# A change to a kernel

A Trainium2 kernel in raw Bass. Each change is traced through the code before it is run; then its result is given, and at the end why.

## The inputs

From the reference program:

~~~python
kernel_name = 'mk_macaron_d1_jaxref_r8_bf0d4b'
_drawn_inputs = setup_inputs
def setup_inputs(seed: int=0):
    np.random.seed(seed)
    _w = jnp.asarray
    def _L0_attn_setup():
        import jax, jax.numpy as jnp
        import numpy as np
        DIM = 128
        HEADS = 16
        HEAD_DIM = 64
        WINDOW = 64
        key = jax.random.key(seed)
        ks = jax.random.split(key, 9)
        s = lambda fan_in: 1.0 / np.sqrt(fan_in)
        x = jax.random.normal(ks[0], (2, 256, DIM), dtype=jnp.float32)
        W1 = jax.random.uniform(ks[1], (DIM, DIM), jnp.float32, -s(DIM), s(DIM))
        b1 = jax.random.uniform(ks[2], (DIM,), jnp.float32, -s(DIM), s(DIM))
        W2 = jax.random.uniform(ks[3], (DIM, DIM), jnp.float32, -s(DIM), s(DIM))
        b2 = jax.random.uniform(ks[4], (DIM,), jnp.float32, -s(DIM), s(DIM))
        Wg = jax.random.uniform(ks[5], (3 * HEADS * HEAD_DIM, DIM), jnp.float32, -s(DIM), s(DIM))
        bg = jax.random.uniform(ks[6], (3 * HEADS * HEAD_DIM,), jnp.float32, -s(DIM), s(DIM))
        Wo = jax.random.uniform(ks[7], (DIM, HEADS * HEAD_DIM), jnp.float32, -s(HEADS * HEAD_DIM), s(HEADS * HEAD_DIM))
        bo = jax.random.uniform(ks[8], (DIM,), jnp.float32, -s(HEADS * HEAD_DIM), s(HEADS * HEAD_DIM))
        return {'x': x, 'W1': W1, 'b1': b1, 'W2': W2, 'b2': b2, 'Wg': Wg, 'bg': bg, 'Wo': Wo, 'bo': bo}
    _L0_attn_in = _L0_attn_setup()
    def _L0_ffn_setup():
        import jax, jax.numpy as jnp
        import numpy as np
        DIM = 128
        HIDDEN = 384
        SCALE = 1.0 / 127.0
        def _dequant(w_int, dtype):
            return w_int.astype(dtype) * jnp.asarray(SCALE, dtype)
        key = jax.random.key(seed)
        k_x, k_g, k_u, k_d = jax.random.split(key, 4)
        x = jax.random.normal(k_x, (4, 256, DIM), dtype=jnp.float32)
        w_gate = jax.random.randint(k_g, (HIDDEN, DIM), -127, 128, dtype=jnp.int32)
        w_up = jax.random.randint(k_u, (HIDDEN, DIM), -127, 128, dtype=jnp.int32)
        w_down = jax.random.randint(k_d, (DIM, HIDDEN), -127, 128, dtype=jnp.int32)
        return {'x': x, 'w_gate': w_gate, 'w_up': w_up, 'w_down': w_down}
    _L0_ffn_in = _L0_ffn_setup()
    _d = {'L0_attn_x': _L0_attn_in['x'], 'L0_attn_W1': _L0_attn_in['W1'], 'L0_attn_b1': _L0_attn_in['b1'], 'L0_attn_W2': _L0_attn_in['W2'], 'L0_attn_b2': _L0_attn_in['b2'], 'L0_attn_Wg': _L0_attn_in['Wg'], 'L0_attn_bg': _L0_attn_in['bg'], 'L0_attn_Wo': _L0_attn_in['Wo'], 'L0_attn_bo': _L0_attn_in['bo'], 'L0_ffn_w_gate': _L0_ffn_in['w_gate'], 'L0_ffn_w_up': _L0_ffn_in['w_up'], 'L0_ffn_w_down': _L0_ffn_in['w_down']}
    _x0 = _d['L0_attn_x']
    _d['L0_attn_x'] = jax.random.normal(jax.random.fold_in(jax.random.key(seed), 1), (4, 1024, 128), dtype=_x0.dtype)
    del _x0
    return _d
def setup_inputs(seed=0):
    import zlib
    import numpy as np
    out = dict(_drawn_inputs(seed))
    spreads = {}
    factors = {'L0_attn_W1': 8.0,
     'L0_attn_b1': 8.0,
     'L0_attn_W2': 8.0,
     'L0_attn_b2': 8.0,
     'L0_attn_Wg': 8.0,
     'L0_attn_bg': 8.0,
     'L0_attn_Wo': 8.0,
     'L0_attn_bo': 8.0}
    for name, (base, spread) in spreads.items():
        noise = np.random.default_rng([zlib.crc32(name.encode()), seed]).standard_normal(out[name].shape)
        drawn = base * np.exp(spread * noise) if base else spread * noise
        out[name] = jnp.asarray(drawn.astype(out[name].dtype))
    for name, factor in factors.items():
        out[name] = (out[name] * factor).astype(out[name].dtype)
    return out
~~~

## The kernel

This version passes the check below. Parts that the changes do not touch are left out, as marked.

~~~python
from contextlib import ExitStack
import concourse.bass as bass
from concourse import mybir
F32 = mybir.dt.float32
F32R = mybir.dt.float32r
BF16 = mybir.dt.bfloat16
I32 = mybir.dt.int32
ALU = mybir.AluOpType
ACT = mybir.ActivationFunctionType
AX = mybir.AxisListType
P = 128
BANK = 512
MASKED = -3.0e38
EPS = 1e-5
class Tally:
    def __init__(self, sem, events, step=1):
        self.sem, self.events, self.step = sem, list(events), step
        self.per_pass = len(self.events) * step
    def after(self, event, turn):
        return (turn + 1) * self.per_pass + (self.events.index(event) + 1) * self.step
    def before(self, event, turn):
        return turn * self.per_pass + (self.events.index(event) + 1) * self.step
def macaron(nc, x, w1t, b1, w2t, b2, wqkvt, bqk, bv, wot, bo, wgatet, wupt, wdownt, out):
    TOK, D = x.shape
    BATCH, N = 4, TOK // 4
    DH, WINDOW = 64, 64
    PAIRS = wot.shape[0] // P
    TURNS = BATCH * PAIRS
    HID = wgatet.shape[1]
    HB = HID // P
    FS = 1.0 / 127.0
    CH = 512
    CHUNKS = TOK // CH
    CT = CH // P
    assert D == P and N == 1024 and CH == BANK
    STEPS = N // P
# ... lines 37 to 42 left out
    T_LAG, PV_LAG = 3, 5
    HEADS = "AB"
    SCORE = (0, 2)
    TRANSPOSED = (4, 5)
    ATTEND = 6
    MISC = 7
    ATTEND_AT = {5: 0, 7: 1, 1: 2, 3: 3}
    OUTPUTS = {6: "o0", 0: "o1", 2: "o2", 4: "o3"}
    JOBS = {1: "v0", 2: "k0", 3: "v1", 4: "k1", 5: "q0", 6: "q1"}
    FIRST = {"k0": 4, "k1": 5, "q0": 6, "q1": 3}
    JOB_ORDER = list(JOBS.values())
    T_BANK = {"ln1": 1, "ln2": 7}
    DOWN = 0
    WORK = 7
    hidden_keys = [(q * P + WINDOW, w) for q, w in zip(at_step, width)]
    EARLY = [lo >= BANK for lo, _ in hidden_keys]
    with ExitStack() as ctx:
        def sb(name, shape, dt=F32):
            return ctx.enter_context(nc.sbuf_tensor(name, shape, dt))
        def sem(name):
            return ctx.enter_context(nc.semaphore(name))
# ... lines 64 to 71 left out
        bo_row = sb("bo_row", [1, P])
        ones_row = sb("ones_row", [1, P])
        bo_all = sb("bo_all", [P, P])
        wo_sb = sb("wo_sb", [P, PAIRS, P])
# ... lines 76 to 78 left out
        h_sb = sb("h_sb", [P, TOK])
        probs = [sb(f"probs{c}", [P, 2, width[c]]) for c in range(STEPS)]
# ... lines 81 to 84 left out
        recips = sb("recips", [P, STEPS, 2])
        qt = [[sb(f"qt{r}{s}", [P, N], F32R) for s in range(2)] for r in range(2)]
        kt = [[sb(f"kt{r}{s}", [P, N], F32R) for s in range(2)] for r in range(2)]
        wq_sb = sb("wq_sb", [P, PAIRS * P])
        vs = [sb(f"vs{r}", [P, STEPS, P]) for r in range(2)]
        ends = {c: sb(f"ends{c}", [P, 2 * DH]) for c in range(STEPS) if shared[c]}
        vh = sb("vh", [P, STEPS - 1, P])
        attn = sb("attn", [P, STEPS // 2, 2 * P])
        hslot = [sb(f"hslot{r}", [P, N]) for r in range(2)]
        wslot = [sb(f"wslot{r}", [P, 3, P]) for r in range(2)]
        bslot = [sb(f"bslot{r}", [P, 2]) for r in range(2)]
        LNS = ["ln1", "ln2"]
        xn = {"ln1": [sb(f"xn_ln1{k}", [P, CT, D]) for k in range(2)], "ln2": [sb("xn_ln2", [P, CT, D])]}
# ... lines 98 to 100 left out
        veps = {ln: sb(f"veps_{ln}", [P, CT]) for ln in LNS}
        mhalf = sb("mhalf", [P, CT])
        xth = [sb(f"xth{k}", [P, 2, CH], F32R) for k in range(2)]
        gated = sb("gated", [P, HB, CH])
        hidden = [probst[k][:].rearrange("p t q -> p (t q)")[:, 0:HB * CH].rearrange("p (j n) -> p j n", j=HB) for k in range(2)]
        x2t = sb("x2t", [P, CH])
        y1 = sb("y1", [P, CH])
        iload = probs[1][:].rearrange("p h n -> p (h n)").bitcast(I32)
        bvx = vs[0]
        banks = ctx.enter_context(nc.psum_tensor("banks", [P, 8, BANK], F32))
        ints_loaded = sem("ints_loaded")
        x_loaded = [sem(f"x_loaded{k}") for k in range(3)]
        loaded = sem("loaded")
# ... lines 114 to 117 left out
        bq_scaled = sem("bq_scaled")
        bvx_ready = sem("bvx_ready")
        bo_done = sem("bo_done")
        stored = sem("stored")
        idle = sem("idle")
        table = sem("table")
        class Phase:
            pass
        def phase(name, lns):
            t = Phase()
            T = lambda n, ev, step=1: Tally(sem(f"{name}_{n}"), ev, step)
            t.stat = {ln: T(f"stat_{ln}", [f"{s}{k}" for s in "sa" for k in range(CT)]) for ln in lns}
            t.rstd = {ln: T(f"rstd_{ln}", ["e", "r"]) for ln in lns}
            t.norm = {ln: T(f"norm_{ln}", [f"n{k}" for k in range(CT)] if ln == "ln1" else ["n3"]) for ln in lns}
            t.tr = {ln: T(f"tr_{ln}", ["t"]) for ln in lns}
            t.copied = {ln: T(f"copied_{ln}", ["c"]) for ln in lns}
            t.xlo = T("xlo", ["l"])
            t.gu = T("gu", [f"g{j}" for j in range(HB)] + [f"u{j}" for j in range(HB)])
            t.silu = T("silu", [f"g{j}" for j in range(HB)])
            t.hid = T("hid", [f"h{j}" for j in range(HB)])
            t.down = T("down", ["d"])
            t.x1 = T("x1", ["x"])
            t.biased = T("biased", ["b"])
            t.m1 = T("m1", ["m"])
            t.y1 = T("y1", ["y"])
            t.m2 = T("m2", ["m"])
            t.h = T("h", ["h"])
            return t
        pa, pd = phase("a", LNS), phase("d", LNS[:1])
        T = lambda n, ev, step=1: Tally(sem(n), ev, step)
        by_head = [f"{c}{h}" for c in range(STEPS) for h in HEADS]
# ... lines 149 to 156 left out
        def taker(c, g):
            return int(g == 2) if c % 2 else g % 2
# ... lines 159 to 161 left out
        proj_qk = T("proj_qk", ["k0", "k1", "q0", "q1"])
# ... lines 163 to 166 left out
        wo_done = T("wo_done", ["o0", "o1", "o2", "o3"])
        wo_added = T("wo_added", ["o0", "o1", "o2", "o3"])
        halves = T("halves", HEADS, 16)
        slots = T("slots", ["h", "w", "q", "b"], 16)
        credits = {
            "sync": [slots, halves],
            "vector": [masked, maxed, inverted, taken[1], v_done, wo_added, qk_done],
            "scalar": [exped, taken[0], attn_out, qk_high],
            "tensor": [scored, turned, attended, proj_qk, proj_v, wo_done],
            "gpsimd": [normed],
        }
        for t in (pa, pd):
            credits["vector"] += [*t.stat.values(), t.xlo, t.hid, t.x1]
            credits["gpsimd"] += [*t.rstd.values(), t.norm["ln1"], t.biased]
            credits["tensor"] += [*t.tr.values(), t.gu, t.down, t.m1, t.m2]
            credits["scalar"] += [*t.copied.values(), t.silu, t.y1, t.h]
        credits["vector"] += [pa.norm["ln2"]]
        def done(eng, tally, event, t):
            if t >= 0:
                eng.wait_ge(tally.sem, tally.after(event, t))
        def chunk(t):
            return slice(t * CH, (t + 1) * CH)
        def give_credits(eng, name):
            for t in credits[name]:
                eng.sem_inc(t.sem, t.per_pass)
        def half(h):
            return slice(DH * h, DH * h + DH)
        def back(i, c, lag):
            return (i, c - lag) if c >= lag else (i - 1, c - lag + STEPS)
        def two_back(i, c):
            p = c // 2
            return (p - 2, i) if p >= 2 else (p + 2, i - 1)
        def last_pair(i, p):
            return (p - 1, i) if p else (STEPS // 2 - 1, i - 1)
        def job_turn(job, i):
            return i + 1 if job[0] in "kq" else i - 1 if job in ("o1", "o2", "o3") else i
        def runs(job, carry, more):
            return more if job[0] in "kq" else carry or job not in ("o1", "o2", "o3")
        block = ctx.enter_context(nc.Block())
        @block.sync
        def _(sp):
# ... lines 208 to 210 left out
            x_parts = [slice(0, CT), slice(CT, 2 * CT), slice(2 * CT, TOK // P)]
            sp.dma_start(resident[:, x_parts[0], :], x_src[:, x_parts[0], :]).then_inc(x_loaded[0], 16)
            for dst, src in ((iload[:, 0:HID], wgatet), (iload[:, HID:2 * HID], wupt),
                             (iload[:, 2 * HID:3 * HID].rearrange("p (j n) -> p j n", j=HB), wdownt.rearrange("(j p) n -> p j n", p=P))):
                sp.dma_start(dst, src).then_inc(ints_loaded, 16)
            for k in (1, 2):
                sp.dma_start(resident[:, x_parts[k], :], x_src[:, x_parts[k], :]).then_inc(x_loaded[k], 16)
            for dst, src in (
                (w1_sb[:], w1t), (w2_sb[:], w2t), (b1_sb[:], b1), (b2_sb[:], b2),
                (bqk_sb[:], bqk.rearrange("p (g t) -> p g t", t=2)), (bv_sb[:], bv),
                (wo_sb[:], wot.rearrange("(g p) n -> p g n", p=P)), (bo_row[:], bo), (wq_sb[:], wqkvt[:, 0:PAIRS * P]),
            ):
                sp.dma_start(dst, src).then_inc(loaded, 16)
            w_src = wqkvt.rearrange("p (t g n) -> p t g n", t=3, n=P)
            def load_slots(n, r):
                h_at = sp.snap((n // PAIRS) * N) if not isinstance(n, int) else 0
                g_at = sp.snap(n % PAIRS) if not isinstance(n, int) else n
                if not isinstance(n, int):
                    sp.wait_ge(proj_v.sem, proj_v.after("v1", n - 2))
                    sp.wait_ge(qk_done.sem, qk_done.after("q1", n - 2))
                if not (isinstance(n, int) and n == 0):
                    sp.wait_ge(slots.sem, slots.after("b", n - 1))
                sp.dma_start(hslot[r][:], h_sb[:, bass.ds(h_at, N)]).then_inc(slots.sem, 16)
                sp.dma_start(wslot[r][:, 1:3, :].unsqueeze(2), w_src[:, 1:3, bass.ds(g_at, 1), :]).then_inc(slots.sem, 16)
                sp.dma_start(wslot[r][:, 0:1, :], wq_sb[:].rearrange("p (g n) -> p g n", n=P)[:, bass.ds(g_at, 1), :]).then_inc(slots.sem, 16)
                sp.dma_start(bslot[r][:].unsqueeze(1), bqk_sb[:, bass.ds(g_at, 1), :]).then_inc(slots.sem, 16)
            sp.wait_ge(bq_scaled, 2)
            sp.wait_ge(pa.h.sem, pa.h.after("h", N // CH - 1))
            load_slots(0, 0)
            load_slots(1, 1)
            def value_halves(n, r):
                sp.wait_ge(v_done.sem, v_done.after("v1", n))
                sp.wait_ge(attended.sem, attended.after(STEPS // 2 - 1, n - 1))
                for h in range(2):
                    sp.dma_start(vh[half(h), :, half(h)], vs[r][0:DH, 1:STEPS, half(h)]).then_inc(halves.sem, 16)
            sp.wait_ge(zeroed, 1)
            sp.wait_ge(pa.h.sem, pa.h.after("h", CHUNKS - 1))
            with sp.Fori(0, TURNS // 2 - 1) as i:
                for r in range(2):
                    value_halves(i * 2 + r, r)
                    load_slots(i * 2 + 2 + r, r)
            for r in range(2):
                value_halves(TURNS - 2 + r, r)
            out_dst = out.rearrange("(k p) d -> p k d", p=P)
            with sp.Fori(0, CHUNKS) as t:
                at = sp.snap(t * CT)
                sp.wait_ge(pd.x1.sem, pd.x1.after("x", t))
                sp.dma_start(out_dst[:, bass.ds(at, CT), :], resident[:, bass.ds(at, CT), :]).then_inc(stored, 16)
            sp.wait_ge(stored, 16 * CHUNKS)
        @block.gpsimd
        def _(pool):
# ... lines 262 to 271 left out
            def rstd_of(ph, ln, t):
                done(pool, ph.stat[ln], f"a{CT - 1}", t)
                done(pool, ph.norm[ln], "n3", t - 3)
                pool.sem_inc(idle, 1)
                nc.gpsimd.tensor_scalar(veps[ln][:], mv[ln][t % 3][:, :, 1], EPS, None, ALU.add).then_inc(ph.rstd[ln].sem, 1)
                done(pool, ph.rstd[ln], "e", t)
                nc.gpsimd.tensor_tensor(rstd[ln][t % 3][:], veps[ln][:], mhalf[:], ALU.pow).then_inc(ph.rstd[ln].sem, 1)
            def layernorm(ph, t):
                done(pool, ph.rstd["ln1"], "r", t)
                done(pool, ph.tr["ln1"], "t", t - 2)
                pool.sem_inc(idle, 1)
                for k in range(CT):
                    nc.gpsimd.tensor_scalar(xn["ln1"][t % 2][:, k, :], xres[:, t * CH + k * D:t * CH + (k + 1) * D], mv["ln1"][t % 3][:, k, 0:1],
                                            rstd["ln1"][t % 3][:, k:k + 1], ALU.subtract, ALU.mult).then_inc(ph.norm["ln1"].sem, 1)
            def add_bias(t):
                if t == 0:
                    pool.wait_ge(bo_done, 2)
                done(pool, pa.norm["ln2"], "n3", t)
                here = xres[:, chunk(t)].rearrange("p (k d) -> p k d", d=D)
                nc.gpsimd.tensor_tensor(here, here, bo_all[:].unsqueeze(1).to_broadcast([P, CT, P]), ALU.add).then_inc(pa.biased.sem, 1)
            def feed_forward(ph):
                for t in range(3):
                    rstd_of(ph, "ln1", t)
                    if t < 2:
                        layernorm(ph, t)
                if ph is pa:
                    nc.gpsimd.memset(vh[:], 0.0).then_inc(zeroed, 1)
                for t in range(CHUNKS + 2):
                    if ph is pa and 0 <= t - 2 < CHUNKS:
                        rstd_of(pa, "ln2", t - 2)
                    if t + 2 < CHUNKS:
                        layernorm(ph, t + 2)
                    if ph is pa and 0 <= t - 2 < CHUNKS:
                        add_bias(t - 2)
                    if t + 3 < CHUNKS:
                        rstd_of(ph, "ln1", t + 3)
            feed_forward(pa)
            def normalise(c, i):
                pool.wait_ge(inverted.sem, inverted.after(c, i))
                pool.sem_inc(idle, 1)
                for h in range(2):
                    here = probs[c][:, h, 0:fulls[c] * P]
                    last = nc.gpsimd.tensor_scalar(here, here, recips[:, c, h:h + 1], None, ALU.mult)
                    if shared[c]:
                        last = nc.gpsimd.tensor_scalar(ends[c][:, half(h)], probs[c][:, h, fulls[c] * P:width[c]], recips[:, c, h:h + 1], None, ALU.mult)
                    last.then_inc(normed.sem, 1)
# ... lines 318 to 322 left out
        def _(act):
            give_credits(act, "scalar")
            def queries_keys(name, n, r, bank=MISC):
                kind, j = name[0], int(name[1])
                act.wait_ge(proj_qk.sem, proj_qk.after(name, n))
                nc.scalar.activation((qt if kind == "q" else kt)[r][0][:, j * BANK:(j + 1) * BANK], banks[:, bank, :], ACT.Identity,
                                     bias=bslot[r][:, 0:1] if kind == "q" else bslot[r][:, 1:2]).then_inc(qk_high.sem, 1)
            def copy_transposed(ph, ln, t):
                done(act, ph.tr[ln], "t", t)
                if ln == "ln1":
                    done(act, ph.gu, f"u{HB - 1}", t - 2)
                    nc.scalar.activation(xth[t % 2][:, 0, :], banks[:, T_BANK[ln], :], ACT.Copy).then_inc(ph.copied[ln].sem, 1)
                else:
                    done(act, ph.m1, "m", t - 1)
                    nc.scalar.activation(x2t[:], banks[:, T_BANK[ln], :], ACT.Copy).then_inc(ph.copied[ln].sem, 1)
            def silus(ph, t):
                for j in range(HB):
                    done(act, ph.gu, f"g{j}", t)
                    done(act, ph.hid, f"h{j}", t - 1)
                    nc.scalar.activation(gated[:, j, :], banks[:, 1 + j, :], ACT.Silu, scale=FS).then_inc(ph.silu.sem, 1)
            def inner(t):
                done(act, pa.m1, "m", t)
                done(act, pa.m2, "m", t - 1)
                nc.scalar.activation(y1[:], banks[:, T_BANK["ln2"], :], ACT.Silu, bias=b1_sb[:]).then_inc(pa.y1.sem, 1)
            def hidden_state(t):
                done(act, pa.m2, "m", t)
                nc.scalar.activation(h_sb[:, chunk(t)], banks[:, T_BANK["ln2"], :], ACT.Identity, bias=b2_sb[:]).then_inc(pa.h.sem, 1)
            def feed_forward(ph):
                if ph is pa:
                    copy_transposed(ph, "ln1", 0)
                for t in range(CHUNKS + 3):
                    if t < CHUNKS:
                        silus(ph, t)
                    if ph is pa and t == 0:
                        act.wait_ge(bo_done, 1)
                        nc.scalar.activation(bo_all[:], banks[:, WORK, 0:P], ACT.Copy).then_inc(bo_done, 1)
                    if ph is pa and 0 <= t - 3 < CHUNKS:
                        hidden_state(t - 3)
                    if t + 1 < CHUNKS:
                        copy_transposed(ph, "ln1", t + 1)
                    if ph is pa and 0 <= t - 2 < CHUNKS:
                        if t - 2 == CHUNKS - 1:
                            queries_keys("q0", 0, 0, FIRST["q0"])
                        copy_transposed(pa, "ln2", t - 2)
                        if t - 2 == CHUNKS - 2:
                            queries_keys("k0", 0, 0, FIRST["k0"])
                        if t - 2 == CHUNKS - 1:
                            queries_keys("q1", 0, 0, FIRST["q1"])
                        inner(t - 2)
                        if t - 2 == CHUNKS - 2:
                            queries_keys("k1", 0, 0, FIRST["k1"])
                        if t - 2 == CHUNKS - 1:
                            act.wait_ge(pa.y1.sem, pa.y1.after("y", t - 2))
                            nc.scalar.activation(spare[:], b1_sb[:], ACT.Exp, scale=0.0).then_inc(table, 1)
            feed_forward(pa)
            def exps(c, i):
                act.wait_ge(turned.sem, turned.after((c, groups[c] - 1), i - 1))
                for h in range(2):
                    act.wait_ge(maxed.sem, maxed.after(f"{c}{HEADS[h]}", i))
                    src = banks[:, SCORE[h]:SCORE[h] + 2, :].rearrange("p b n -> p (b n)")[:, 0:width[c]]
                    nc.scalar.activation(probs[c][:, h, :], src, ACT.Exp, bias=negmax[:, c, h:h + 1],
                                         accum_out=sums[:, c, h:h + 1]).then_inc(exped.sem, 1)
            def take(c, g, i):
                act.wait_ge(turned.sem, turned.after((c, g), i))
                act.wait_ge(attended.sem, attended.after(*two_back(i, c)))
                w = min(4, turns_in[c] - 4 * g)
                nc.scalar.activation(probst[c // 2 % 2][:, 4 * g:4 * g + w, c % 2 * P:(c % 2 + 1) * P],
                                     banks[:, TRANSPOSED[g % 2], 0:w * P].rearrange("p (t q) -> p t q", q=P), ACT.Copy).then_inc(taken[0].sem, 1)
            def attention_out(p, i):
                act.wait_ge(attended.sem, attended.after(p, i))
                act.wait_ge(wo_done.sem, wo_done.after(f"o{p}", i - 1))
                nc.scalar.activation(attn[:, p, :], banks[:, ATTEND, 0:2 * P], ACT.Copy).then_inc(attn_out.sem, 1)
            def step(c, i, r, carry=True, more=True):
                ti, tc = back(i, c, T_LAG)
                turning = carry or c >= T_LAG
                mine = [g for g in range(groups[tc]) if turning and taker(tc, g) == 0]
                for g in mine:
                    if g < 2:
                        take(tc, g, ti)
                exps(c, i)
                if c in ATTEND_AT and (carry or c >= PV_LAG):
                    for g in mine:
                        if g >= 2:
                            take(tc, g, ti)
                    attention_out(ATTEND_AT[c], i if c >= PV_LAG else i - 1)
                job = JOBS.get(c, "none")
                if job[0] in "kq" and runs(job, carry, more):
                    queries_keys(job, job_turn(job, i), 1 - r if job_turn(job, 0) else r)
                if c not in ATTEND_AT or not (carry or c >= PV_LAG):
                    for g in mine:
                        if g >= 2:
                            take(tc, g, ti)
            for c in range(STEPS):
                step(c, 0, 0, carry=False)
            with act.Fori(0, TURNS // 2 - 1) as i2:
                for c in range(STEPS):
                    step(c, i2 * 2 + 1, 1)
# ... lines 420 to 434 left out
        def _(dve):
# ... lines 436 to 439 left out
            def statistics(ph, ln, t):
                done(dve, ph.norm[ln], "n3", t - 3)
                if ln == "ln2":
                    done(dve, ph.x1, "x", t)
                for k in range(CT):
                    nc.vector.bn_stats(stats[ln][t % 2][:, k, :], xres[:, t * CH + k * D:t * CH + (k + 1) * D]).then_inc(ph.stat[ln].sem, 1)
                done(dve, ph.stat[ln], f"s{CT - 1}", t)
                for k in range(CT):
                    nc.vector.bn_aggr(mv[ln][t % 3][:, k, :], stats[ln][t % 2][:, k, :]).then_inc(ph.stat[ln].sem, 1)
            def layernorm2(t):
                done(dve, pa.tr["ln2"], "t", t - 1)
                done(dve, pa.rstd["ln2"], "r", t)
                for k in range(CT):
                    last = nc.vector.tensor_scalar(xn["ln2"][0][:, k, :], xres[:, t * CH + k * D:t * CH + (k + 1) * D], mv["ln2"][t % 3][:, k, 0:1],
                                                   rstd["ln2"][t % 3][:, k:k + 1], ALU.subtract, ALU.mult)
                last.then_inc(pa.norm["ln2"].sem, 1)
            def low(ph, t):
                done(dve, ph.copied["ln1"], "c", t)
                done(dve, ph.gu, f"u{HB - 1}", t - 2)
                nc.vector.tensor_tensor(xth[t % 2][:, 1, :], banks[:, T_BANK["ln1"], :], xth[t % 2][:, 0, :], ALU.subtract).then_inc(ph.xlo.sem, 1)
            def gate(ph, t):
                for j in range(HB):
                    done(dve, ph.silu, f"g{j}", t)
                    done(dve, ph.gu, f"u{j}", t)
                    done(dve, ph.down, "d", t - 2)
                    nc.vector.tensor_tensor(hidden[t % 2][:, j, :], gated[:, j, :], banks[:, 1 + HB + j, :], ALU.mult).then_inc(ph.hid.sem, 1)
            def residual(ph, t):
                done(dve, ph.down, "d", t)
                here = xres[:, chunk(t)]
                nc.vector.scalar_tensor_tensor(out=here, in0=banks[:, DOWN, :], scalar=0.5 * FS * FS, in1=here,
                                               op0=ALU.mult, op1=ALU.add).then_inc(ph.x1.sem, 1)
            def queries_keys_low(name, n, r, bank=MISC):
                kind, j = name[0], int(name[1])
                dve.wait_ge(qk_high.sem, qk_high.after(name, n))
                high, low = (t[:, j * BANK:(j + 1) * BANK] for t in (qt if kind == "q" else kt)[r])
                nc.vector.scalar_tensor_tensor(out=low, in0=banks[:, bank, :], scalar=bslot[r][:, 0:1] if kind == "q" else bslot[r][:, 1:2],
                                               in1=high, op0=ALU.add, op1=ALU.subtract).then_inc(qk_done.sem, 1)
            def feed_forward(ph):
                if ph is pa:
                    for t in range(3):
                        dve.wait_ge(x_loaded[t], 16)
                        statistics(ph, "ln1", t)
                        if t == 0:
                            dve.wait_ge(ints_loaded, 16 * 3)
                            nc.vector.tensor_copy(wff[:], iload[:, 0:2 * HID].rearrange("p (j n) -> p j n", n=P)).then_inc(weights_ready, 1)
                            nc.vector.tensor_copy(wdn[:], iload[:, 2 * HID:3 * HID].rearrange("p (j n) -> p j n", n=P)).then_inc(weights_ready, 1)
                if ph is pa:
                    low(ph, 0)
                    dve.wait_ge(loaded, 16 * 9)
                    for g in range(PAIRS):
                        nc.vector.tensor_scalar(bvx[:, g, :], bvx[:, g, :], bv_sb[:, g:g + 1], None, ALU.mult).then_inc(bvx_ready, 1)
                    nc.vector.tensor_scalar(bqk_sb[:, :, 0], bqk_sb[:, :, 0], DH ** -0.5, None, ALU.mult).then_inc(bq_scaled, 1)
                    nc.vector.tensor_scalar(wq_sb[:], wq_sb[:], DH ** -0.5, None, ALU.mult).then_inc(bq_scaled, 1)
                for t in range(CHUNKS + 2):
                    if t < CHUNKS:
                        gate(ph, t)
                    if ph is pa and 0 <= t - 2 < CHUNKS:
                        layernorm2(t - 2)
                    if t + 1 < CHUNKS:
                        low(ph, t + 1)
                    if t + 3 < CHUNKS:
                        statistics(ph, "ln1", t + 3)
                    if 0 <= t - 1 < CHUNKS:
                        residual(ph, t - 1)
                        if ph is pa:
                            statistics(pa, "ln2", t - 1)
                        if ph is pa and t == CHUNKS:
                            queries_keys_low("k0", 0, 0, FIRST["k0"])
                            queries_keys_low("k1", 0, 0, FIRST["k1"])
            feed_forward(pa)
            def row_max(c, i):
# ... lines 511 to 513 left out
                for heads in ([slice(0, 2)] if lo < BANK < hi else [slice(0, 1), slice(1, 2)]):
                    here = rows[:, heads, lo:hi]
                    hidden = mask[:, 0:hi - lo].unsqueeze(1).to_broadcast([P, here.shape[1], hi - lo])
                    last = nc.vector.tensor_tensor(here, here, hidden, ALU.add)
                last.then_inc(masked.sem, 1)
                dve.wait_ge(masked.sem, masked.after(c, i))
                for h in range(2):
                    dve.wait_ge(scored.sem, scored.after(f"{c}{HEADS[h]}", i))
                    nc.vector.tensor_reduce(negmax[:, c, h:h + 1], rows[:, h, 0:hi], AX.X, ALU.max, negate=True).then_inc(maxed.sem, 1)
            def invert(c, i):
                dve.wait_ge(exped.sem, exped.after(f"{c}B", i))
                nc.vector.reciprocal(recips[:, c, :], sums[:, c, :]).then_inc(inverted.sem, 1)
            def take(c, g, i):
                dve.wait_ge(turned.sem, turned.after((c, g), i))
                dve.wait_ge(attended.sem, attended.after(*two_back(i, c)))
                w = min(4, turns_in[c] - 4 * g)
                nc.vector.tensor_copy(probst[c // 2 % 2][:, 4 * g:4 * g + w, c % 2 * P:(c % 2 + 1) * P],
                                      banks[:, TRANSPOSED[g % 2], 0:w * P].rearrange("p (t q) -> p t q", q=P)).then_inc(taken[1].sem, 1)
            def values(name, n, r):
                j = int(name[1])
                dve.wait_ge(proj_v.sem, proj_v.after(name, n))
                nc.vector.tensor_copy(vs[r][:, 4 * j:4 * j + 4, :].rearrange("p m d -> p (m d)"), banks[:, MISC, :]).then_inc(v_done.sem, 1)
# ... lines 536 to 544 left out
            def evict(job, i, r, carry, more):
# ... lines 546 to 553 left out
                else:
                    queries_keys_low(job, job_turn(job, i), 1 - r if job_turn(job, 0) else r)
            def step(c, i, r, carry=True, more=True):
                ti, tc = back(i, c, T_LAG)
                turning = carry or c >= T_LAG
                row_max(c, i)
                for g in range(groups[tc]):
                    if turning and taker(tc, g) == 1:
                        take(tc, g, ti)
                job = JOBS.get(c, "none")
                if job[0] == "v":
                    evict(job, i, r, carry, more)
                invert(c, i)
                if c in OUTPUTS:
                    evict(OUTPUTS[c], i, r, carry, more)
                if job[0] in "kq":
                    evict(job, i, r, carry, more)
            queries_keys_low("q0", 0, 0, FIRST["q0"])
            queries_keys_low("q1", 0, 0, FIRST["q1"])
            for c in range(STEPS):
                step(c, 0, 0, carry=False)
            with dve.Fori(0, TURNS // 2 - 1) as i2:
                for c in range(STEPS):
                    step(c, i2 * 2 + 1, 1)
# ... lines 578 to 595 left out
        def _(pe):
# ... lines 597 to 610 left out
            def gate_up(ph, t):
                done(pe, ph.xlo, "l", t)
                for j in range(2 * HB):
                    if j < HB:
                        done(pe, ph.silu, f"g{j}", t - 1)
                    else:
                        done(pe, ph.hid, f"h{j - HB}", t - 1)
                    if ph is pd and t == 0 and 1 + j == ATTEND:
                        pe.wait_ge(wo_added.sem, wo_added.after("o3", TURNS - 1))
                    mm(banks[:, 1 + j, :], wff[:, j, :], xth[t % 2][:, 0, :], start=True, stop=False)
                    mm(banks[:, 1 + j, :], wff[:, j, :], xth[t % 2][:, 1, :], start=False, stop=True).then_inc(ph.gu.sem, 1)
            def down(ph, t):
                done(pe, ph.hid, f"h{HB - 1}", t)
                done(pe, ph.x1, "x", t - 1)
                for k in range(CT):
# ... lines 626 to 628 left out
                    if k == 1 and ph is pa and 0 <= t - 1 < CHUNKS:
                        transposed(pa, "ln2", t - 1)
                last.then_inc(ph.down.sem, 1)
            def inner(t):
                done(pe, pa.copied["ln2"], "c", t)
                mm(banks[:, T_BANK["ln2"], :], w1_sb[:], x2t[:], start=True, stop=True).then_inc(pa.m1.sem, 1)
            def outer(t):
                done(pe, pa.y1, "y", t)
                mm(banks[:, T_BANK["ln2"], :], w2_sb[:], y1[:], start=True, stop=True).then_inc(pa.m2.sem, 1)
            def project(name, n, r, bank=MISC):
                kind, j = name[0], int(name[1])
                if name == "k0":
                    pe.wait_ge(slots.sem, slots.after("b", n))
                w = wslot[r][:, "qkv".index(kind), :]
                bank = banks[:, bank, :]
                if kind != "v":
                    last = mm(bank, w, hslot[r][:, j * BANK:(j + 1) * BANK], start=True, stop=True)
                else:
                    for m in range(4):
                        toks = slice((4 * j + m) * P, (4 * j + m + 1) * P)
                        last = mm(bank[:, m * P:(m + 1) * P], hslot[r][:, toks], w, start=True, stop=True)
                last.then_inc((proj_v if kind == "v" else proj_qk).sem, 1)
            def feed_forward(ph):
                if ph is pa:
                    transposed(ph, "ln1", 0)
                    pe.wait_ge(weights_ready, 2)
                for t in range(CHUNKS + 3):
                    if t < CHUNKS:
                        gate_up(ph, t)
                    if ph is pa and t == 0:
                        pe.wait_ge(loaded, 16 * 9)
                        pe.wait_ge(consts, 2)
                        pe.wait_ge(bvx_ready, PAIRS)
                        for g in range(PAIRS):
                            mm(banks[:, WORK, 0:P], bvx[:, g, :], wo_sb[:, g, :], start=(g == 0), stop=False)
                        mm(banks[:, WORK, 0:P], ones_row[:], bo_row[:], start=False, stop=True).then_inc(bo_done, 1)
                    if ph is pa and t == 2:
                        pe.wait_ge(bo_done, 2)
                    if ph is pa and 0 <= t - 3 < CHUNKS:
                        outer(t - 3)
                    if t + 1 < CHUNKS:
                        transposed(ph, "ln1", t + 1)
                    if 0 <= t - 1 < CHUNKS:
                        down(ph, t - 1)
                        if ph is pa and t == CHUNKS:
                            project("k0", 0, 0, FIRST["k0"])
                    elif ph is pa and 0 <= t - 2 < CHUNKS:
                        project("q0", 0, 0, FIRST["q0"])
                        transposed(pa, "ln2", t - 2)
                        project("q1", 0, 0, FIRST["q1"])
                    if ph is pa and 0 <= t - 2 < CHUNKS:
                        inner(t - 2)
                    if ph is pa and t == CHUNKS:
                        project("k1", 0, 0, FIRST["k1"])
            pe.wait_ge(gp_const, 5)
            feed_forward(pa)
            def misc_read(job, n):
                if job[0] in "kq":
                    pe.wait_ge(qk_done.sem, qk_done.after(job, n))
                else:
                    pe.wait_ge(v_done.sem, v_done.after(job, n))
# ... lines 690 to 755 left out
            def turns_of(c, i, gs):
                for g in gs:
                    if g < groups[c]:
                        turn(c, g, i)
            def step(c, i, r, carry=True, more=True):
                ti, tc = back(i, c, T_LAG)
                turning = carry or c >= T_LAG
                attending = c in ATTEND_AT and (carry or c >= PV_LAG)
                score(c, i, r)
                if turning:
                    turns_of(tc, ti, (0, 1))
                job = JOBS.get(c, "none")
                if c in JOBS and runs(job, carry, more):
                    k = JOB_ORDER.index(job)
                    earlier = [name for name in JOB_ORDER[:k] if runs(name, carry, more)]
                    name, t = (earlier[-1], i) if earlier else (JOB_ORDER[-1], i - 1)
                    misc_read(name, job_turn(name, t))
                    if not carry and k == 0:
                        done(pe, pa.h, "h", CHUNKS - 1)
                    project(job, job_turn(job, i), 1 - r if job_turn(job, 0) else r)
                if turning and attending:
                    turns_of(tc, ti, (2, 3))
                if attending:
                    attend(ATTEND_AT[c], *((i, r) if c >= PV_LAG else (i - 1, 1 - r)))
                if c in OUTPUTS and runs(OUTPUTS[c], carry, more):
                    output(OUTPUTS[c], job_turn(OUTPUTS[c], i))
                if turning and not attending:
                    turns_of(tc, ti, (2, 3))
# ... lines 784 to 804 left out
def kernel(L0_attn_x, L0_attn_W1, L0_attn_b1, L0_attn_W2, L0_attn_b2, L0_attn_Wg, L0_attn_bg, L0_attn_Wo, L0_attn_bo,
# ... lines 806 to 822 left out
    for name, a in arrays.items():
        feed[f"in_{name}"] = np.ascontiguousarray(a)
        args.append(nc.dram_tensor(f"in_{name}", a.shape, mybir.dt.from_np(a.dtype), kind="ExternalInput").ap())
    out = nc.dram_tensor("y", arrays["x"].shape, F32, kind="ExternalOutput").ap()
# ... lines 827 to 830 left out
~~~

## The check

Each version is built for the chip and then run in the instruction-level simulator with its race detector on. The run must end, and the outputs must be finite and agree with the reference within bounds. A version can fail by a data race, a semaphore race, a deadlock, NaN or inf, wrong values, a read of memory that it has not written, or a refusal by the build. The simulator fills memory that was never written with NaN and refuses most reads of bytes that still belong to an earlier tile. The race detector takes semaphore waits and drains, with what follows from them, as order. Queue order serves between TensorE's matmuls and transposes, except in the row-tile case below; on another engine it does not order a compute instruction's write after an earlier compute instruction's read, whatever the distance. It also counts as data races, when nothing orders them, two engines on one PSUM bank and 32-partition quadrant, reads included; two matmuls from different row tiles of one tiling mode into one bank and quadrant; and two Pool instructions in which different Q7 cores both read or both write the same 16 partitions, the cores being counted from each operand's start partition. A wait on an engine's compute instruction covers its earlier compute instructions. Most reads of SBUF or PSUM bytes last written under another tensor's name are refused, padding included.

## Change 1, to the kernel above

~~~diff
--- before.py
+++ after.py
@@ -85,13 +85,14 @@
         recips = sb("recips", [P, STEPS, 2])
         qt = [[sb(f"qt{r}{s}", [P, N], F32R) for s in range(2)] for r in range(2)]
         kt = [[sb(f"kt{r}{s}", [P, N], F32R) for s in range(2)] for r in range(2)]
-        wq_sb = sb("wq_sb", [P, PAIRS * P])
+        wq_sb = probs[3][:].rearrange("p h n -> p (h n)")[:, 0:PAIRS * P]
+        wsplit = sb("wsplit", [P, 2, 2, P], F32R)
         vs = [sb(f"vs{r}", [P, STEPS, P]) for r in range(2)]
         ends = {c: sb(f"ends{c}", [P, 2 * DH]) for c in range(STEPS) if shared[c]}
         vh = sb("vh", [P, STEPS - 1, P])
         attn = sb("attn", [P, STEPS // 2, 2 * P])
         hslot = [sb(f"hslot{r}", [P, N]) for r in range(2)]
-        wslot = [sb(f"wslot{r}", [P, 3, P]) for r in range(2)]
+        wslot = [sb("wslot0", [P, 3, P]), sb("wslot1", [P, 1, P])]
         bslot = [sb(f"bslot{r}", [P, 2]) for r in range(2)]
         LNS = ["ln1", "ln2"]
         xn = {"ln1": [sb(f"xn_ln1{k}", [P, CT, D]) for k in range(2)], "ln2": [sb("xn_ln2", [P, CT, D])]}
@@ -101,6 +102,12 @@
         veps = {ln: sb(f"veps_{ln}", [P, CT]) for ln in LNS}
         mhalf = sb("mhalf", [P, CT])
         xth = [sb(f"xth{k}", [P, 2, CH], F32R) for k in range(2)]
+        hsplit = [xth[k][:].rearrange("p a n -> p (a n)") for k in range(2)]
+        wk_raw = vs[1][:].rearrange("p k d -> p (k d)")
+        w_parts = (kt[1], kt[0])
+        h_parts = qt[1]
+        h_dram = nc.dram_tensor("h_split", [P, 2, TOK], F32, kind="Internal").ap()
+        w_dram = nc.dram_tensor("w_split", [P, 2, 2, PAIRS * P], F32, kind="Internal").ap()
         gated = sb("gated", [P, HB, CH])
         hidden = [probst[k][:].rearrange("p t q -> p (t q)")[:, 0:HB * CH].rearrange("p (j n) -> p j n", j=HB) for k in range(2)]
         x2t = sb("x2t", [P, CH])
@@ -121,6 +128,11 @@
         stored = sem("stored")
         idle = sem("idle")
         table = sem("table")
+        w_high = sem("w_high")
+        w_low = sem("w_low")
+        w_stored = sem("w_stored")
+        h_stored = [sem(f"h_stored{k}") for k in range(2)]
+        first_slot = sem("first_slot")
         class Phase:
             pass
         def phase(name, lns):
@@ -142,6 +154,8 @@
             t.y1 = T("y1", ["y"])
             t.m2 = T("m2", ["m"])
             t.h = T("h", ["h"])
+            t.h_high = T("h_high", ["h"])
+            t.h_low = T("h_low", ["h"])
             return t
         pa, pd = phase("a", LNS), phase("d", LNS[:1])
         T = lambda n, ev, step=1: Tally(sem(n), ev, step)
@@ -167,19 +181,20 @@
         wo_done = T("wo_done", ["o0", "o1", "o2", "o3"])
         wo_added = T("wo_added", ["o0", "o1", "o2", "o3"])
         halves = T("halves", HEADS, 16)
-        slots = T("slots", ["h", "w", "q", "b"], 16)
+        slots = T("slots", ["h", "w", "b"], 16)
+        parts = T("parts", ["h0", "h1", "w"], 16)
         credits = {
-            "sync": [slots, halves],
+            "sync": [slots, parts, halves],
             "vector": [masked, maxed, inverted, taken[1], v_done, wo_added, qk_done],
             "scalar": [exped, taken[0], attn_out, qk_high],
             "tensor": [scored, turned, attended, proj_qk, proj_v, wo_done],
             "gpsimd": [normed],
         }
         for t in (pa, pd):
-            credits["vector"] += [*t.stat.values(), t.xlo, t.hid, t.x1]
+            credits["vector"] += [*t.stat.values(), t.xlo, t.hid, t.x1, t.h_low]
             credits["gpsimd"] += [*t.rstd.values(), t.norm["ln1"], t.biased]
             credits["tensor"] += [*t.tr.values(), t.gu, t.down, t.m1, t.m2]
-            credits["scalar"] += [*t.copied.values(), t.silu, t.y1, t.h]
+            credits["scalar"] += [*t.copied.values(), t.silu, t.y1, t.h, t.h_high]
         credits["vector"] += [pa.norm["ln2"]]
         def done(eng, tally, event, t):
             if t >= 0:
@@ -218,7 +233,7 @@
             for dst, src in (
                 (w1_sb[:], w1t), (w2_sb[:], w2t), (b1_sb[:], b1), (b2_sb[:], b2),
                 (bqk_sb[:], bqk.rearrange("p (g t) -> p g t", t=2)), (bv_sb[:], bv),
-                (wo_sb[:], wot.rearrange("(g p) n -> p g n", p=P)), (bo_row[:], bo), (wq_sb[:], wqkvt[:, 0:PAIRS * P]),
+                (wo_sb[:], wot.rearrange("(g p) n -> p g n", p=P)), (bo_row[:], bo), (wq_sb, wqkvt[:, 0:PAIRS * P]), (wk_raw, wqkvt[:, PAIRS * P:2 * PAIRS * P]),
             ):
                 sp.dma_start(dst, src).then_inc(loaded, 16)
             w_src = wqkvt.rearrange("p (t g n) -> p t g n", t=3, n=P)
@@ -231,13 +246,44 @@
                 if not (isinstance(n, int) and n == 0):
                     sp.wait_ge(slots.sem, slots.after("b", n - 1))
                 sp.dma_start(hslot[r][:], h_sb[:, bass.ds(h_at, N)]).then_inc(slots.sem, 16)
-                sp.dma_start(wslot[r][:, 1:3, :].unsqueeze(2), w_src[:, 1:3, bass.ds(g_at, 1), :]).then_inc(slots.sem, 16)
-                sp.dma_start(wslot[r][:, 0:1, :], wq_sb[:].rearrange("p (g n) -> p g n", n=P)[:, bass.ds(g_at, 1), :]).then_inc(slots.sem, 16)
+                sp.dma_start(wslot[r][:, 2 - 2 * r, :].unsqueeze(1), w_src[:, 2, bass.ds(g_at, 1), :]).then_inc(slots.sem, 16)
                 sp.dma_start(bslot[r][:].unsqueeze(1), bqk_sb[:, bass.ds(g_at, 1), :]).then_inc(slots.sem, 16)
+            def store_rows(t):
+                sp.wait_ge(pa.h_low.sem, pa.h_low.after("h", t))
+                for k in range(2):
+                    sp.dma_start(h_dram[:, k, chunk(t)], h_parts[k][:, t % 2 * CH:(t % 2 + 1) * CH].bitcast(F32)).then_inc(h_stored[t % 2], 16)
+            def load_parts(n):
+                h_at = sp.snap((n // PAIRS) * N) if not isinstance(n, int) else 0
+                g_at = sp.snap((n % PAIRS) * P) if not isinstance(n, int) else n * P
+                if not isinstance(n, int):
+                    sp.wait_ge(proj_qk.sem, proj_qk.after("q1", n - 1))
+                    sp.wait_ge(parts.sem, parts.after("w", n - 2))
+                for k in range(2):
+                    sp.dma_start(hsplit[k].bitcast(F32), h_dram[:, k, bass.ds(h_at, N)]).then_inc(parts.sem, 16)
+                sp.dma_start(wsplit[:].bitcast(F32), w_dram[:, :, :, bass.ds(g_at, P)]).then_inc(parts.sem, 16)
             sp.wait_ge(bq_scaled, 2)
+            for j, src in enumerate((wq_sb, wk_raw)):
+                sp.dma_start(wslot[0][:, j, :], src[:, 0:P]).then_inc(first_slot, 16)
+            for j in range(2):
+                sp.wait_ge(w_low, j + 1)
+                for k in range(2):
+                    sp.dma_start(w_dram[:, j, k, :], w_parts[j][k][:].bitcast(F32)).then_inc(w_stored, 16)
+            store_rows(0)
+            store_rows(1)
             sp.wait_ge(pa.h.sem, pa.h.after("h", N // CH - 1))
             load_slots(0, 0)
             load_slots(1, 1)
+            for t in range(2, CHUNKS - 2):
+                store_rows(t)
+            sp.wait_ge(pa.gu.sem, pa.gu.after(f"u{HB - 1}", CHUNKS - 1))
+            sp.wait_ge(w_stored, 16 * 4)
+            for k in range(2):
+                sp.wait_ge(h_stored[k], 16 * (CHUNKS - 2))
+            load_parts(1)
+            for t in range(CHUNKS - 2, CHUNKS):
+                store_rows(t)
+            for k in range(2):
+                sp.wait_ge(h_stored[k], 16 * CHUNKS)
             def value_halves(n, r):
                 sp.wait_ge(v_done.sem, v_done.after("v1", n))
                 sp.wait_ge(attended.sem, attended.after(STEPS // 2 - 1, n - 1))
@@ -249,6 +295,7 @@
                 for r in range(2):
                     value_halves(i * 2 + r, r)
                     load_slots(i * 2 + 2 + r, r)
+                    load_parts(i * 2 + 2 + r)
             for r in range(2):
                 value_halves(TURNS - 2 + r, r)
             out_dst = out.rearrange("(k p) d -> p k d", p=P)
@@ -347,6 +394,15 @@
             def hidden_state(t):
                 done(act, pa.m2, "m", t)
                 nc.scalar.activation(h_sb[:, chunk(t)], banks[:, T_BANK["ln2"], :], ACT.Identity, bias=b2_sb[:]).then_inc(pa.h.sem, 1)
+                act.wait_ge(pa.h.sem, pa.h.after("h", t))
+                if t >= 2:
+                    act.wait_ge(h_stored[t % 2], 16 * 2 * (t // 2))
+                nc.scalar.activation(h_parts[0][:, t % 2 * CH:(t % 2 + 1) * CH], h_sb[:, chunk(t)], ACT.Copy).then_inc(pa.h_high.sem, 1)
+            def weight_parts():
+                act.wait_ge(bq_scaled, 2)
+                act.wait_ge(loaded, 16 * 10)
+                for j, src in enumerate((wq_sb, wk_raw)):
+                    nc.scalar.activation(w_parts[j][0][:], src, ACT.Copy).then_inc(w_high, 1)
             def feed_forward(ph):
                 if ph is pa:
                     copy_transposed(ph, "ln1", 0)
@@ -356,6 +412,8 @@
                     if ph is pa and t == 0:
                         act.wait_ge(bo_done, 1)
                         nc.scalar.activation(bo_all[:], banks[:, WORK, 0:P], ACT.Copy).then_inc(bo_done, 1)
+                    if ph is pa and t == 1:
+                        weight_parts()
                     if ph is pa and 0 <= t - 3 < CHUNKS:
                         hidden_state(t - 3)
                     if t + 1 < CHUNKS:
@@ -365,6 +423,7 @@
                             queries_keys("q0", 0, 0, FIRST["q0"])
                         copy_transposed(pa, "ln2", t - 2)
                         if t - 2 == CHUNKS - 2:
+                            act.wait_ge(w_stored, 16 * 4)
                             queries_keys("k0", 0, 0, FIRST["k0"])
                         if t - 2 == CHUNKS - 1:
                             queries_keys("q1", 0, 0, FIRST["q1"])
@@ -413,6 +472,9 @@
                         if g >= 2:
                             take(tc, g, ti)
             for c in range(STEPS):
+                if c == 1:
+                    for k in range(2):
+                        act.wait_ge(h_stored[k], 16 * CHUNKS)
                 step(c, 0, 0, carry=False)
             with act.Fori(0, TURNS // 2 - 1) as i2:
                 for c in range(STEPS):
@@ -468,6 +530,16 @@
                 here = xres[:, chunk(t)]
                 nc.vector.scalar_tensor_tensor(out=here, in0=banks[:, DOWN, :], scalar=0.5 * FS * FS, in1=here,
                                                op0=ALU.mult, op1=ALU.add).then_inc(ph.x1.sem, 1)
+            def weight_rests():
+                for j, src in enumerate((wq_sb, wk_raw)):
+                    dve.wait_ge(w_high, j + 1)
+                    nc.vector.tensor_tensor(w_parts[j][1][:], src, w_parts[j][0][:], ALU.subtract).then_inc(w_low, 1)
+            def row_rests(t):
+                done(dve, pa.h_high, "h", t)
+                if t >= 2:
+                    dve.wait_ge(h_stored[t % 2], 16 * 2 * (t // 2))
+                cols = slice(t % 2 * CH, (t % 2 + 1) * CH)
+                nc.vector.tensor_tensor(h_parts[1][:, cols], h_sb[:, chunk(t)], h_parts[0][:, cols], ALU.subtract).then_inc(pa.h_low.sem, 1)
             def queries_keys_low(name, n, r, bank=MISC):
                 kind, j = name[0], int(name[1])
                 dve.wait_ge(qk_high.sem, qk_high.after(name, n))
@@ -485,11 +557,11 @@
                             nc.vector.tensor_copy(wdn[:], iload[:, 2 * HID:3 * HID].rearrange("p (j n) -> p j n", n=P)).then_inc(weights_ready, 1)
                 if ph is pa:
                     low(ph, 0)
-                    dve.wait_ge(loaded, 16 * 9)
+                    dve.wait_ge(loaded, 16 * 10)
                     for g in range(PAIRS):
                         nc.vector.tensor_scalar(bvx[:, g, :], bvx[:, g, :], bv_sb[:, g:g + 1], None, ALU.mult).then_inc(bvx_ready, 1)
                     nc.vector.tensor_scalar(bqk_sb[:, :, 0], bqk_sb[:, :, 0], DH ** -0.5, None, ALU.mult).then_inc(bq_scaled, 1)
-                    nc.vector.tensor_scalar(wq_sb[:], wq_sb[:], DH ** -0.5, None, ALU.mult).then_inc(bq_scaled, 1)
+                    nc.vector.tensor_scalar(wq_sb, wq_sb, DH ** -0.5, None, ALU.mult).then_inc(bq_scaled, 1)
                 for t in range(CHUNKS + 2):
                     if t < CHUNKS:
                         gate(ph, t)
@@ -503,6 +575,10 @@
                         residual(ph, t - 1)
                         if ph is pa:
                             statistics(pa, "ln2", t - 1)
+                        if ph is pa and t == 2:
+                            weight_rests()
+                        if ph is pa and 3 <= t <= CHUNKS:
+                            row_rests(t - 3)
                         if ph is pa and t == CHUNKS:
                             queries_keys_low("k0", 0, 0, FIRST["k0"])
                             queries_keys_low("k1", 0, 0, FIRST["k1"])
@@ -571,6 +647,9 @@
             queries_keys_low("q0", 0, 0, FIRST["q0"])
             queries_keys_low("q1", 0, 0, FIRST["q1"])
             for c in range(STEPS):
+                if c == 1:
+                    for t in range(CHUNKS - 2, CHUNKS):
+                        row_rests(t)
                 step(c, 0, 0, carry=False)
             with dve.Fori(0, TURNS // 2 - 1) as i2:
                 for c in range(STEPS):
@@ -637,16 +716,25 @@
                 mm(banks[:, T_BANK["ln2"], :], w2_sb[:], y1[:], start=True, stop=True).then_inc(pa.m2.sem, 1)
             def project(name, n, r, bank=MISC):
                 kind, j = name[0], int(name[1])
+                whole = isinstance(n, int) and n == 0
                 if name == "k0":
+                    if whole:
+                        pe.wait_ge(slots.sem, slots.after("b", n))
+                        pe.wait_ge(first_slot, 16 * 2)
+                    else:
+                        pe.wait_ge(parts.sem, parts.after("w", n - 1))
+                if name == "v0":
                     pe.wait_ge(slots.sem, slots.after("b", n))
-                w = wslot[r][:, "qkv".index(kind), :]
                 bank = banks[:, bank, :]
-                if kind != "v":
-                    last = mm(bank, w, hslot[r][:, j * BANK:(j + 1) * BANK], start=True, stop=True)
-                else:
+                if kind == "v":
                     for m in range(4):
                         toks = slice((4 * j + m) * P, (4 * j + m + 1) * P)
-                        last = mm(bank[:, m * P:(m + 1) * P], hslot[r][:, toks], w, start=True, stop=True)
+                        last = mm(bank[:, m * P:(m + 1) * P], hslot[r][:, toks], wslot[r][:, 2 - 2 * r, :], start=True, stop=True)
+                elif whole:
+                    last = mm(bank, wslot[0][:, "qk".index(kind), :], hslot[r][:, j * BANK:(j + 1) * BANK], start=True, stop=True)
+                else:
+                    for t, (sw, sh) in enumerate(((0, 0), (0, 1), (1, 0))):
+                        last = mm(bank, wsplit[:, "qk".index(kind), sw, :], hsplit[sh][:, j * BANK:(j + 1) * BANK], start=t == 0, stop=t == 2)
                 last.then_inc((proj_v if kind == "v" else proj_qk).sem, 1)
             def feed_forward(ph):
                 if ph is pa:
@@ -656,7 +744,7 @@
                     if t < CHUNKS:
                         gate_up(ph, t)
                     if ph is pa and t == 0:
-                        pe.wait_ge(loaded, 16 * 9)
+                        pe.wait_ge(loaded, 16 * 10)
                         pe.wait_ge(consts, 2)
                         pe.wait_ge(bvx_ready, PAIRS)
                         for g in range(PAIRS):
~~~

### Trace

1. Hunks, in order.
- Allocation: `wq_sb` becomes a view of `probs[3]`; new `wsplit`; `wslot1` shrinks to one block.
- Aliases: `hsplit`=`xth`, `wk_raw`=`vs[1]`, `w_parts`=(`kt[1]`,`kt[0]`), `h_parts`=`qt[1]`; DRAM `h_dram`, `w_dram`.
- New semaphores `w_high`, `w_low`, `w_stored`, `h_stored[0..1]`, `first_slot`; tallies `h_high`, `h_low`, `parts`; `slots` has three events.
- Sync: tenth load; `load_slots` loses a DMA; `store_rows`, `load_parts`.
- ScalarE: high parts, waits on `w_stored`, `h_stored`.
- VectorE: `weight_rests`, `row_rests`.
- TensorE: for n≥1 `project` waits on `parts` for `k0` and takes three matmuls per q/k job; it waits on `slots` for `v0`.

2. Numbers. TOK=4096, CHUNKS=8. HEADS·HEAD_DIM=1024 gives PAIRS=8, TURNS=32. `after(e,t)=(t+1)·per_pass+(index+1)·step`. For `slots` per_pass=48, credit 48, so `after("b",n)=48(n+2)`: 96 after `load_slots(0,0)`. `wq_sb` needs 2·width[3]≥1024; `width` is left out (lines 37 to 42).

3. Does `parts` count right? Credit 48. `load_parts(1)` brings 96. `project("k0",1)` waits `after("w",0)`=48+48=96. `load_parts(2)` waits `after("w",0)`=96 before issuing and brings 144; `project("k0",2)` waits `after("w",1)`=144. The last call is i=14, r=1, n=31, ending at 48·32=1536=`after("w",30)`. Every wait is for a whole batch. `load_parts(n)` first waits `proj_qk.after("q1",n-1)`, which follows TensorE's wait for the previous batch and its last reads of `hsplit` and `wsplit`. Counts and reuse hold.

4. Does `h_stored` count right? Each `store_rows(t)` adds 32 to `h_stored[t%2]`. Chunks 0..5 give 96=16·(CHUNKS-2) each; chunks 6, 7 give 128=16·CHUNKS. Overwriting slot `t%2` waits 32·(t//2): t=2 gives 32, t=7 gives 96, the full count of earlier stores on that slot. The next store on that semaphore needs `h_low(t)`, which follows these waits on both engines. Closed by `act.wait_ge(h_stored[t % 2], 16 * 2 * (t // 2))` and its VectorE twin.

5. Weight parts. `weight_parts` waits `bq_scaled` 2 and `loaded` 160, writes `kt[1][0]`, `kt[0][0]`; `weight_rests` waits `w_high`; stores wait `w_low`. `kt[0][0]` is rewritten by `queries_keys("k0",0,...)` after `act.wait_ge(w_stored, 16 * 4)`; the low half follows through `qk_high`. `kt[1]` is rewritten later on the same queues. `wq_sb` (`probs[3]`) is read by the `first_slot` DMA; TensorE waits `first_slot` 32 before `k0`, which precedes all scores and so `exps(3,0)`. `vs[1]` is first written in turn 1, after the same chain. Operands are SBUF, starting at partition 0; the DMAs bitcast to F32, so none casts.

6. Is `xth` free for `load_parts(1)`? `sp.wait_ge(pa.gu.sem, pa.gu.after("u2", 7))` covers the last `gate_up` reads. It loads columns 0:1024, chunks 0 and 1, stored by then. Turn 8 reads chunks 2, 3, behind the 128 waits. The phase d writes into `xth` come after turn 31's projections through lines left out.

7. Can the startup deadlock? TensorE at t=8 needs `slots` 96; sync gets there after `store_rows(1)`, needing `row_rests(1)` at VectorE t=4, which needs `hidden_state(1)` at ScalarE t=4. Available. `hidden_state(t)` waits for store t-2, needing `row_rests(t-2)` at VectorE t+1, while ScalarE is at t+3. No cycle. `row_rests(6)` and `(7)` come after VectorE `step(0,0)`. `hidden_state(6)` waits 96 (store 4), `hidden_state(7)` waits 96 (store 5); sync issues both before any later wait. ScalarE's wait for 128 precedes `step(1,0)`; VectorE runs both `row_rests` before its `step(1,0)`; sync needs only `gu`, `w_stored` and the 96 counts. It resolves. `qt[1]` is rewritten at c=5 after that ScalarE wait.

8. Steady-state deadlock? Sync trip i=0, r=0: `value_halves(0,0)`, then `load_slots(2,0)` waits `v1` turn 0 and `qk_done q1` turn 0, then `load_parts(2)` waits `proj_qk q1` turn 1, issued at c=6 of turn 0. r=1: `value_halves(1,1)` waits `v1` of turn 1 (c=3) and `attended(3,0)` (turn 1, c=3); `k0` for turn 2 at c=2 needs only `load_parts(2)`, already issued. No cycle in the printed lines.

9. What did the removed wait cover? Before, `project("k0",n)` waited `slots.after("b",n)`. That ordered the DMA into `bslot[r]` before the matmul, and `queries_keys` read `bias=bslot[r][:, 1:2]` after `act.wait_ge(proj_qk.sem, proj_qk.after(name, n))`. Now, for n≥1, `k0` waits only on `parts`, and the `slots` wait sits at `v0` of turn n. `k0` for turn n runs at c=2 of turn n-1, when TensorE has waited only `slots.after("b",n-1)`. Is the write `sp.dma_start(bslot[r][:].unsqueeze(1), ...)` of turn n ordered before the read?

10. Turn 1. `step(2,0,0)` calls `queries_keys("k0",1,1)`, which reads `bslot[1]`, written by `load_slots(1,1)`; complete at `slots`=144. Waits on `slots` so far: sync waited 96 before `load_slots(1,1)`; TensorE waited 96 at the first `k0` and at `v0` of turn 0. After `load_slots(1,1)` sync waits on `h_low`, `gu`, `w_stored`, `h_stored`, and `load_parts(1)` with an integer n skips its waits. None is `slots` 144. The first such wait is in `load_slots(2,0)`, inside the loop; nothing TensorE or ScalarE waits on before c=2 of turn 0 is shown to follow it (`halves` of turn 0 is issued before it).

11. Does `parts` 96 imply it, since `load_parts(1)` is issued later on the same queue? The Trainium skill, DMA: Bandwidth & Descriptors, states that completion is not FIFO per issuing engine and that the ordering an author has is the completion semaphore. It also says a strongly ordered semaphore write lands after earlier writes of its SDMA engine, so on the chip two 16-engine DMAs may in practice be in order. The check takes only waits and drains as order, and a wait on `parts` is a wait on other DMAs. The write of `bslot[1]` and ScalarE's read are unordered, as is VectorE's read in `queries_keys_low`.

12. Later turns. `load_slots(2,0)` is followed directly by `load_parts(2)`, which waits on `proj_qk` and `parts` only. `k0` for turn 2 reads `bslot[0]`, needing `slots` 192; TensorE has waited 144 at `v0` of turn 1. The same gap recurs through turn 31. For n≥1 `hslot` and `wslot` are now read only by `v` jobs, behind the `v0` wait.

13. Does sync's wait for `slots` 96 still have one meaning? `load_slots(1,1)` issues only after sync's own wait for 96. TensorE's waits for 96 come later, possibly with turn 1's increments in flight; sync's wait already proved turn 0 complete, and the earlier version had this shape with `k0`. The new `v0` wait for `after("b",n)` may coincide with batch n+1, which sync issues only after waiting that same count. It closes on `sp.wait_ge(slots.sem, slots.after("b", n - 1))`.

14. Space: `wq_sb` frees 4096 bytes and `wslot1` 1024; `wsplit` adds 2048. The total falls. The deciding lines of `score`, `turn`, `attend`, `evict` are partly left out and are not guessed at. The three matmuls drop only the low·low term.

15. Forecast. Counts, aliases and startup order hold. The fault is the lost order between the `bslot` DMA of turn n and its reads by ScalarE and VectorE, first at c=2 of turn 0 on `bslot[1]`. It is absent from the waits on every schedule, though the data will likely have landed. A data race is expected; a build refusal over the float32r views is a lesser possibility.

Verdict before the run: it fails with a data race (chance of passing: 10 in 100).

### Result

The version passed the check. It also gave the right result on a Trainium2 chip.

## Why change 1 passed

A near version deadlocked:

~~~text
DeadlockException: Deadlock detected!
simulate(): machine quiescent with 39 timeline(s) still parked — deadlock:
  core 0 I-2033: parked on SemWait { wait: SyncWait { sync_type: semaphore, id: 175, ant_name: Some("qk_high"), wait_mode: sem_ge_imm, wait_value: Some(9), wait_reg: None }, receive_overhead_ns: 7 }
  core 0 I-3496: parked on SemWait { wait: SyncWait { sync_type: semaphore, id: 182, ant_name: Some("parts"), wait_mode: sem_ge_imm, wait_value: Some(144), wait_reg: None }, receive_overhead_ns: 29 }
[cut]
~~~

From that version to this one:

~~~diff
--- before.py
+++ after.py
@@ -258,5 +258,5 @@
                 if not isinstance(n, int):
                     sp.wait_ge(proj_qk.sem, proj_qk.after("q1", n - 1))
-                    sp.wait_ge(parts.sem, parts.after("w", n - 1))
+                    sp.wait_ge(parts.sem, parts.after("w", n - 2))
                 for k in range(2):
                     sp.dma_start(hsplit[k].bitcast(F32), h_dram[:, k, bass.ds(h_at, N)]).then_inc(parts.sem, 16)
@@ -723,5 +723,5 @@
                         pe.wait_ge(first_slot, 16 * 2)
                     else:
-                        pe.wait_ge(parts.sem, parts.after("w", n))
+                        pe.wait_ge(parts.sem, parts.after("w", n - 1))
                 if name == "v0":
                     pe.wait_ge(slots.sem, slots.after("b", n))
~~~

Two places could have broken.

The first is the `parts` count. The credit is 48 and there is no load for turn 0, so `load_parts(1)` brings 96 and batch n ends at 48(n+1), which is `parts.after("w", n - 1)`. The near version's `parts.after("w", n)` asks 144 at n=1 while the semaphore holds 96. The message shows I-3496 parked on `parts` 144. It is likely TensorE's `k0`, since the wait is immediate and sync's loop waits are computed at run time. I-2033 on `qk_high` 9 is likely `queries_keys_low("k0", 1, ...)` behind it. Sync's near wait for `n - 1` also asks 144 before issuing the batch that supplies it.

The second is `bslot`. The old `slots` wait at `k0` ordered it, and that wait is gone for n≥1. Sync issues `load_slots(n)` before `load_parts(n)`, and `pe.wait_ge(parts.sem, parts.after("w", n - 1))` takes the later batch's full count. The check states only that a wait on an engine's compute instruction covers its earlier compute instructions; that it also took the full count of sync's later `parts` DMAs to cover the earlier `bslot` DMA is likely, as the version passed. The Trainium skill, DMA: Bandwidth & Descriptors, supports the order on the chip: descriptors are consumed in ring order, a 128-partition transfer uses all 16 engines, and each engine's increment lands after its earlier writes.

The trace in hindsight. Step 11 went wrong: "a wait on `parts` is a wait on other DMAs. The write of `bslot[1]` and ScalarE's read are unordered". It assumed the check gives no order between DMAs that sync issues. It cited the strongly ordered increment but discounted it as "may in practice be in order". The page's counterexample is a later DMA on one engine. The `parts` DMAs write `hsplit[k]` and `wsplit[:]` over 128 partitions, hence 16 engines. The printed order, `load_slots(i * 2 + 2 + r, r)` then `load_parts(i * 2 + 2 + r)`, and `load_slots(1, 1)` before `load_parts(1)`, was there to read. Step 12's "same gap recurs" and step 15's "absent from the waits on every schedule" fall with it. The counts in steps 3, 4 and 14 recount correctly, and no second fault was named.

To carry over. When a change replaces a wait on one DMA's semaphore by a wait on another's, check whether the awaited DMA is issued later from the same engine, spans all 16 DMA engines and is waited to its full count before calling the earlier write unordered. When a credited tally skips its first turn, recount the wait value for the first turn that uses it.
